# A change to a kernel

A Trainium2 kernel in Tile. Each change is traced through the code before it is run; then its result is given, and at the end why.

## The inputs

From the reference program:

~~~python
kernel_name = 'mk_hybrid_d2_jaxref_r8_9a4760'
~~~

The reference program's inputs, by name, type and shape:

~~~text
L0_attn_a_x: float32 [2, 512, 512]
L0_attn_a_Wq_d: float32 [512, 12]
L0_attn_a_bq_d: float32 [12]
L0_attn_a_W_qk: float32 [12, 128]
L0_attn_a_b_qk: float32 [128]
L0_attn_a_Wkv_d: float32 [512, 4]
L0_attn_a_bkv_d: float32 [4]
L0_attn_a_Wv_u: float32 [4, 512]
L0_attn_a_bv_u: float32 [512]
L0_attn_a_Wo: float32 [512, 512]
L0_attn_a_bo: float32 [512]
L0_attn_b_Wq: float32 [4096, 512]
L0_attn_b_Wkr: float32 [512, 512]
L0_attn_b_Wdk: float32 [512, 512]
L0_attn_b_Wupk: float32 [512, 512]
L0_attn_b_Wupv: float32 [1024, 512]
L0_attn_b_Wo: float32 [512, 4096]
L0_ffn_weight: float32 [512, 512]
L0_ffn_bias: float32 [512]
L0_ffn_lora_A: float32 [3, 16, 512]
L0_ffn_lora_B: float32 [3, 512, 16]
L0_ffn_lora_start_indices: int32 [4]
L1_attn_a_wq_a: float32 [192, 512]
L1_attn_a_q_norm_w: float32 [192]
L1_attn_a_wq_b: float32 [6144, 192]
L1_attn_a_wkv_a: float32 [128, 512]
L1_attn_a_kv_norm_w: float32 [64]
L1_attn_a_wkv_b: float32 [8192, 64]
L1_attn_a_wo: float32 [512, 4096]
L1_attn_b_qkv_w: float32 [512, 1536]
L1_attn_b_qkv_b: float32 [1536]
L1_attn_b_out_w: float32 [512, 512]
L1_attn_b_out_b: float32 [512]
L1_ffn_W_base: float32 [512, 512]
L1_ffn_b_base: float32 [512]
L1_ffn_W_router: float32 [8, 512]
L1_ffn_A: float32 [8, 16, 512]
L1_ffn_B: float32 [8, 512, 16]
~~~

## The kernel

This version passes the check below. Parts that the changes do not touch are left out, as marked.

~~~python
from contextlib import ExitStack
import numpy as np
import concourse.bass as bass
import concourse.tile as tile
from concourse import mybir
from concourse._compat import with_exitstack
from concourse.masks import make_identity
F32 = mybir.dt.float32
I32 = mybir.dt.int32
AF = mybir.ActivationFunctionType
ALU = mybir.AluOpType
AX = mybir.AxisListType
B, S, D = 2, 512, 512
P = 128
NT = S // P
KC = D // P
NTILES = B * NT
H = 32
class Block:
    def __init__(self, ctx, tc, x, out):
# ... lines 21 to 23 left out
        pool = lambda name, bufs, **kw: ctx.enter_context(tc.tile_pool(name=name, bufs=bufs, **kw))
        self.const = pool("const", 1)
        self.w = pool("w", 2)
        self.work = pool("work", 2)
        self.small = pool("small", 6)
        self.psum = pool("psum", 2, space=bass.MemoryType.PSUM)
        self.turns = 0
        self.x = []
        for t in range(NTILES):
            xt = self.const.tile([P, D], F32, tag=f"x{t}", name=f"x{t}")
            nc.sync.dma_start(out=xt, in_=x[t])
            self.x.append(xt)
        self.xT = [
            self.const.tile([P, KC, S], F32, tag=f"xT{b}", name=f"xT{b}") for b in range(B)
        ]
        self.ident = self.const.tile([P, P], F32, tag="ident", name="ident")
# ... lines 40 to 54 stand in the diff
        return t
    def load_row(self, src, width, tag, parts=P, dtype=F32):
        t = self.w.tile([parts, width], dtype, tag=tag, name=tag, bufs=1)
        self.nc.sync.dma_start(out=t, in_=src.broadcast_to([parts, width]))
        return t
    def bank(self, tag, bufs):
        return self.psum.tile([P, 512], F32, tag=tag, name=tag, bufs=bufs)
    def proj(self):
        return self.bank("pj", 2)
    def tr(self):
        return self.bank("tp", 2)
    def sc(self):
        return self.bank("sc", 3)
    def av(self):
        return self.bank("av", 1)
    def turn(self):
        self.turns = (self.turns + 1) % 8
        tag, bufs = (
            ("sc", 3), ("pj", 2), ("tp", 2), ("sc", 3), ("pj", 2), ("tp", 2), ("sc", 3), ("av", 1)
        )[self.turns]
        return self.bank(tag, bufs)
    def sm(self, width, tag):
        return self.small.tile([P, width], F32, tag=tag, name=tag)
    def chain(self, out, pairs):
        for i, (lhsT, rhs) in enumerate(pairs):
            self.nc.tensor.matmul(out, lhsT, rhs, start=(i == 0), stop=(i == len(pairs) - 1))
    def layernorm(self, t):
        nc = self.nc
        stats = self.sm(6, "ln_stats")
        nc.vector.bn_stats(stats, self.x[t])
        mv = self.sm(2, "ln_mv")
        nc.vector.bn_aggr(mv, stats)
        rstd = self.inv_sqrt(mv[:, 1:2], 1.0, 1e-5)
        xn = self.work.tile([P, D], F32, tag="xn", name="xn")
        nc.vector.tensor_scalar(xn, self.x[t], mv[:, 0:1], rstd, ALU.subtract, ALU.mult)
        tp = self.tr()
        for c in range(KC):
            nc.tensor.transpose(tp[:, bass.ts(c, P)], xn[:, bass.ts(c, P)], self.ident)
        nc.scalar.copy(
            self.xT[t // NT][:, :, bass.ts(t % NT, P)], tp.rearrange("p (c q) -> p c q", c=KC)
        )
    def inv_sqrt(self, v, scale, eps):
        ve = self.sm(1, "ve")
        self.nc.vector.tensor_scalar(ve, v, scale, eps, ALU.mult, ALU.add)
        r = self.sm(1, "rstd")
        self.nc.gpsimd.tensor_tensor(r, ve, self.mhalf, ALU.pow)
        return r
    def layernorm_all(self):
        for t in range(NTILES):
            self.layernorm(t)
    def add_bias(self, bias):
        for t in range(NTILES):
# ... lines 107 to 123 stand in the diff
            row = probs[:, qt, :kv]
            nc.scalar.activation(row, ps[:, :kv], AF.Exp, bias=nmax, scale=1.0, accum_out=total)
            inv = self.sm(1, "inv")
# ... lines 127 to 137 stand in the diff
                    tp[:, bass.ts(qt, P)], probs[:, qt, bass.ts(kc, P)], self.ident
                )
# ... lines 140 to 152 stand in the diff
        due = []
        for u in range(-1, n + 1):
            pieces = [due.pop(0)] if due else []
            for j in range(NT):
                for m, (kind, g) in enumerate(
                    ((0, 0), (1, 1), (0, 2), (1, 3), (0, 1), (1, 0), (0, 3), (1, 2))
                    if j
                    else ((0, 0), (0, 1), (0, 2), (0, 3), (1, 0), (1, 1), (1, 2), (1, 3))
                ):
                    if kind == 0 and u + 1 < n:
                        score(u + 1, j, g)
                    if kind == 1 and 0 <= u < n:
                        transposed(u, j, g)
                if pieces and j < 3:
                    of, done = pieces[0]
                    if done < len(after):
                        after[done](of)
                        pieces[0] = (of, done + 1)
            for of, done in pieces:
                for f in after[done:]:
                    f(of)
            if 0 <= u < n:
                values(u)
                due.append((u, 0))
            if u + 1 < n:
                maxima(u + 1)
    @staticmethod
    def run_units(units):
        prev, hook = None, None
        for front, back, after in units:
            state = front()
            if hook:
                hook()
            hook = None
            if prev:
                prev[0](prev[1])
                hook = prev[2]
            prev = (back, state, after)
        if hook:
            hook()
        prev[0](prev[1])
        if prev[2]:
            prev[2]()
def attn_latent_small(k, a):
    nc, tc = k.nc, k.tc
    with ExitStack() as ctx:
        lp = ctx.enter_context(tc.tile_pool(name="a", bufs=2))
        one = lambda shape, tag: lp.tile(shape, F32, tag=tag, name=tag, bufs=1)
# ... lines 201 to 210 left out
        wo = k.load(a["a_wo"], [P, KC, D], "w8", 5)
        bo = k.load_row(a["a_bo"], D, "bias")
        spare = 4
        nm = []
# ... lines 215 to 218 left out
        keys, qs, vals = [], [], []
        def prepare(b):
# ... lines 221 to 233 left out
            for t in range(8):
                g = t % 4
                rows = slice(32 * g, 32 * g + 32)
# ... lines 237 to 267 left out
        ps = k.proj()
# ... lines 269 to 273 left out
        ps = k.proj()
# ... lines 275 to 279 left out
        qm, probs, sums, ctxs = {}, {}, {}, {}
        rows = [slice(32 * g, 32 * g + 32) for g in range(4)]
        def score(u, qt, g):
            b, half, i = quartets[u]
            ps = k.turn()
            nc.tensor.matmul(
                ps,
                qs[b][rows[g], 4 * half + i, bass.ts(qt, P)],
                keys[b][rows[g]],
                start=True,
                stop=True,
            )
            at = 32 * g + spare
            nc.vector.tensor_reduce(
                nm[u % 2][:, qt, at : at + 1], ps, AX.X, ALU.max, negate=True
            )
        def maxima(u):
            b, half, i = quartets[u]
            tp = k.turn()
            for qt in range(NT):
                nc.tensor.transpose(tp[:, bass.ts(qt, P)], nm[u % 2][:, qt], k.ident)
            t = lp.tile([P, S], F32, tag="qm", name="qm")
            nc.vector.tensor_tensor(t, tp, qs[b][:, 4 * half + i], ALU.add)
            qm[u] = t
        def transposed(u, kc, g):
            b, half, i = quartets[u]
            if (u, kc) not in probs:
                tag, bufs = (("probs", 2), ("pT", 2), ("w8", 5))[(4 * u + kc) % 3]
                pool = k.w if tag == "w8" else k.work
                probs[u, kc] = pool.tile([P, 4, S], F32, tag=tag, name="pt", bufs=bufs)
            ps = k.turn()
            nc.tensor.matmul(
                ps, keys[b][rows[g], bass.ts(kc, P)], qm[u][rows[g]], start=True, stop=True
            )
            nc.scalar.activation(probs[u, kc][:, g], ps, AF.Exp)
        def values(u):
            b, half, i = quartets[u]
            acc = k.turn()
            for kc in range(NT):
                pt = probs.pop((u, kc))
                for g in range(4):
                    nc.tensor.matmul(
                        acc[rows[g]],
                        vals[b][:, kc, i],
                        pt[:, g],
                        start=(kc == 0),
                        stop=(kc == NT - 1),
                    )
            if i == 0:
                sums[b, half] = one([P, S], "raw")
                nc.scalar.copy(sums[b, half], acc)
            else:
                nc.vector.tensor_tensor(sums[b, half], acc, sums[b, half], ALU.add)
        def divide(u):
            b, half, i = quartets[u]
            if i < 3:
                return
            raw = sums[b, half]
            tp = k.turn()
            for qt in range(NT):
                nc.tensor.transpose(tp[:, bass.ts(qt, P)], raw[:, bass.ts(qt, P)], k.ident)
            part = tp.rearrange("p (n s) -> p n s", s=32)[:, :, 0:20].rearrange(
                "p n (i e) -> p n i e", e=5
            )
            inv = k.small.tile([P, 16, 4], F32, tag="inv_all", name="inv_all")
            nc.vector.reciprocal(inv, part[:, :, :, 4])
            if half == 0:
                ctxs[b] = one([P, 2, 16, 4, 4], "ctx")
            nc.vector.tensor_tensor(
                ctxs[b][:, half],
                part[:, :, :, 0:4],
                inv.unsqueeze(3).broadcast_to([P, 16, 4, 4]),
                ALU.mult,
            )
# ... lines 354 to 361 left out
        def project(u):
# ... lines 363 to 366 left out
            tp = k.turn()
            for t in range(NT):
                nc.tensor.transpose(tp[:, bass.ts(t, P)], flat[:, t], k.ident)
            ctxT = one([P, S], "ctxT")
# ... lines 371 to 375 left out
        with tc.manual_schedule(engines={mybir.EngineType.PE}):
# ... lines 377 to 379 left out
def ffn_lora(k, a):
    nc, tc = k.nc, k.tc
    with ExitStack() as ctx:
        lp = ctx.enter_context(tc.tile_pool(name="f0", bufs=2))
# ... lines 384 to 388 left out
        rows = k.load(a["c_lora"], [48, 3], "c_lora", 1)
# ... lines 390 to 392 left out
        for b in range(B):
# ... lines 394 to 396 left out
            both = lp.tile([48, 2], F32, tag="both", name="both")
# ... lines 398 to 415 left out
def attn_gqa(k, a):
    nc, tc = k.nc, k.tc
    G, J = 8, 4
    with ExitStack() as ctx:
        lp = ctx.enter_context(tc.tile_pool(name="b", bufs=2))
        one = lambda shape, tag: lp.tile(shape, F32, tag=tag, name=tag, bufs=1)
        wdk = k.load(a["b_wdk"], [P, KC, D], "w8", 5)
        tables = {}
# ... lines 424 to 426 left out
        def load(g):
            return dict(
                wq=k.load(a["b_wq"][g], [P, KC, J * P], "w8", 5),
                wo=k.load(a["b_wo"][g], [P, J, D], "w8", 5),
                wkr=k.load(a["b_wkr"][g], [P, KC, P], "w3", 6),
                wupk=k.load(a["b_wupk"][g], [P, KC, P], "w3", 6),
                wupv=k.load(a["b_wupv"][g], [P, KC, P], "w3", 6),
            )
# ... lines 435 to 444 left out
        def rope(ps, kind, out):
            cos, sin = tables["cos" + kind], tables["sin" + kind]
            t1 = lp.tile([P, S], F32, tag="t1", name="t1")
            t2 = lp.tile([P, S], F32, tag="t2", name="t2")
            nc.vector.tensor_tensor(t1, ps, cos, ALU.mult)
            nc.vector.tensor_tensor(t2[0:64], ps[64:128], sin[64:128], ALU.mult)
            nc.vector.tensor_tensor(t2[64:128], ps[0:64], sin[0:64], ALU.mult)
            nc.gpsimd.tensor_tensor(out, t1, t2, ALU.add)
        def prepare(w):
            kT, v = [], []
            for b in range(B):
                ps = k.proj()
                k.chain(
                    ps,
                    [(w["wkr"][:, c], k.xT[b][:, c]) for c in range(KC)]
                    + [(w["wupk"][:, c], ckvT[b][:, c]) for c in range(KC)],
                )
                kt = lp.tile([P, S], F32, tag=f"kT{b}", name=f"kT{b}")
                rope(ps, "k", kt)
                kT.append(kt)
                ps = k.proj()
                for t in range(NT):
                    k.chain(
                        ps[:, bass.ts(t, P)],
                        [(ckvT[b][:, c, bass.ts(t, P)], w["wupv"][:, c]) for c in range(KC)],
                    )
                vt = lp.tile([P, NT, P], F32, tag=f"v{b}", name=f"v{b}")
                nc.scalar.copy(vt.rearrange("p t d -> p (t d)"), ps)
                v.append(vt)
            return kT, v
        ctxs = {}
        def unit(w, kT, v, g, b, j):
            def front():
                ps = k.proj()
# ... lines 479 to 490 stand in the diff
                    ps = k.proj()
                    k.chain(ps, [(ctxs[b][:, i, bass.ts(t, P)], w["wo"][:, i]) for i in range(J)])
                    k.add_to_x(b * NT + t, ps)
            return front, back, after if j == J - 1 else None
        def units():
            nonlocal w
            for g in range(G):
                now = w
                if g + 1 < G:
                    w = load(g + 1)
                kT, v = prepare(now)
                for b in range(B):
                    for j in range(J):
                        yield unit(now, kT, v, g, b, j)
        k.run_units(units())
def attn_mla(k, a):
    nc, tc = k.nc, k.tc
    G, J = 8, 4
    QL, KL = 192, 64
    scale = float(1.0 / np.sqrt(np.float32(192)))
    with ExitStack() as ctx:
        lp = ctx.enter_context(tc.tile_pool(name="m", bufs=2))
        one = lambda shape, tag: lp.tile(shape, F32, tag=tag, name=tag, bufs=1)
        wa = k.load(a["m_wa"], [P, KC, QL + KL + 64], "w8", 5)
        nw = k.load_row(a["m_nw"], QL + KL, "m_nw")
        cosq, sinq = one([P, S], "cosq"), one([P, S], "sinq")
        nc.sync.dma_start(out=cosq[64:128], in_=a["c_m_cosq"])
        nc.sync.dma_start(out=sinq[64:128], in_=a["c_m_sinq"])
        cosk, sink = one([P, NT, 32], "cosk"), one([P, NT, 32], "sink")
        nc.sync.dma_start(out=cosk, in_=a["c_m_cosk"])
        nc.sync.dma_start(out=sink, in_=a["c_m_sink"])
        def load(g):
            w = dict(
                qn=k.load(a["m_wqn"][g], [P, J, QL], "w3", 6),
                wk=k.load(a["m_wk"][g], [P, J, KL], "w3", 6),
                wv=k.load(a["m_wv"][g], [P, J, KL], "w3", 6),
                wo=k.load(a["m_wo"][g], [P, J, D], "w8", 5),
                q0=lp.tile([P, J, P], F32, tag="q0", name="q0"),
                q1=lp.tile([64, J, P], F32, tag="q1", name="q1"),
            )
            nc.sync.dma_start(out=w["q0"][:, :, 64:128], in_=a["m_wpe0"][g])
            nc.sync.dma_start(out=w["q1"][:, :, 64:128], in_=a["m_wpe1"][g])
            return w
# ... lines 534 to 537 left out
        kT = [one([P, S], f"kT{b}") for b in range(B)]
        vals = [one([P, NT, KL], f"vals{b}") for b in range(B)]
        for t in range(NTILES):
            b, tt = divmod(t, NT)
# ... lines 542 to 556 left out
            t1 = lp.tile([P, 4, 32], F32, tag="kr", name="kr")
# ... lines 558 to 563 left out
            tp = k.tr()
# ... lines 565 to 570 left out
        def prepare(w):
# ... lines 572 to 576 left out
            nc.vector.tensor_copy(
                w["q0"][:, :, 0:KL], ps[:, : J * KL].rearrange("p (j c) -> p j c", j=J)
            )
            ps = k.proj()
            for j in range(J):
                nc.tensor.matmul(
                    ps[:64, bass.ts(j, KL)], w["qn"][:, j, P:QL], w["wk"][:, j], start=True, stop=True
# ... lines 584 to 588 left out
            for pair in range(J // 2):
                ps = k.proj()
                for e in range(2):
                    j = 2 * pair + e
                    nc.tensor.matmul(
                        ps[64 * e : 64 * e + 64], w["wv"][:, j], w["wo"][:, j], start=True, stop=True
                    )
                nc.scalar.copy(m[:, pair], ps)
            return m
        accs, ctxs = {}, {}
        def unit(w, m, b, j):
            pair, e = divmod(j, 2)
            def front():
                ps = k.proj()
                k.chain(ps, [(w["q0"][:, j], lat0[b]), (w["q1"][:, j], lat1[b])])
                q = lp.tile([P, S], F32, tag="q", name="q")
                t1 = lp.tile([P, S], F32, tag="t1", name="t1")
                t2 = lp.tile([P, S], F32, tag="t2", name="t2")
                nc.scalar.mul(q[0:64], ps[0:64], scale)
                pe = slice(64, 128)
                nc.vector.tensor_tensor(t1[pe], ps[pe], cosq[pe], ALU.mult)
# ... lines 610 to 624 stand in the diff
                for t in range(NT):
                    ps = k.proj()
                    k.chain(ps, [(ctxs[b][:, i, bass.ts(t, P)], m[:, i]) for i in range(J // 2)])
                    k.add_to_x(b * NT + t, ps)
            return front, back, after if j == J - 1 else None
        def units():
            nonlocal w
            for g in range(G):
                now = w
                if g + 1 < G:
                    w = load(g + 1)
                m = prepare(now)
                for b in range(B):
                    for j in range(J):
                        yield unit(now, m, b, j)
        k.run_units(units())
def ffn_moe(k, a, last=False):
    nc, tc = k.nc, k.tc
    E, R = 8, 16
    with ExitStack() as ctx:
        lp = ctx.enter_context(tc.tile_pool(name="f1", bufs=3))
        w = k.load(a["f1_w"], [P, KC, D], "w8", 5)
        war = k.load(a["f1_ar"], [P, KC, E * R + E], "w3", 6)
        wb = k.load(a["f1_b"], [P, D], "w3", 6)
# ... lines 649 to 652 left out
        def best(p, name):
            top = k.sm(1, name)
            nc.vector.tensor_reduce(top, p, AX.X, ALU.max)
            cand = lp.tile([P, E], F32, tag="cand", name="cand")
            nc.vector.scalar_tensor_tensor(cand, p, top, order, ALU.is_equal, ALU.mult)
            first = k.sm(1, "first")
# ... lines 659 to 662 left out
        def front(t):
# ... lines 664 to 675 left out
            both = k.sm(1, "both")
            nc.vector.tensor_tensor(both, p1, p2, ALU.add)
            inv = k.sm(1, "inv")
            nc.vector.reciprocal(inv, both)
            c1 = lp.tile([P, E], F32, tag="c1", name="c1")
            nc.vector.tensor_scalar(c1, hot1, p1, None, ALU.mult)
            c2 = lp.tile([P, E], F32, tag="c2", name="c2")
            nc.vector.scalar_tensor_tensor(c2, hot2, p2, c1, ALU.mult, ALU.add)
            comb = lp.tile([P, E], F32, tag="comb", name="comb")
            nc.vector.tensor_scalar(comb, c2, inv, 2.0, ALU.mult, ALU.mult)
            hw = lp.tile([P, E, R], F32, tag="hw", name="hw")
            nc.vector.tensor_tensor(
                hw,
                ps[:, : E * R].rearrange("p (e r) -> p e r", e=E),
                comb.unsqueeze(2).broadcast_to([P, E, R]),
                ALU.mult,
            )
            return hw
        def back(t, hw):
            b, cols = t // NT, bass.ts(t % NT, P)
            tp = k.tr()
            nc.tensor.transpose(tp[:, :P], hw.rearrange("p e r -> p (e r)"), k.ident)
            hT = lp.tile([P, P], F32, tag="hT", name="hT")
            nc.scalar.copy(hT, tp[:, :P])
            ps = k.sc()
            k.chain(ps, [(k.xT[b][:, c, cols], w[:, c]) for c in range(KC)] + [(hT, wb)])
            k.add_to_x(t, ps)
            if last:
                nc.sync.dma_start(out=k.out[t], in_=k.x[t])
        prev = None
        for t in range(NTILES):
            hw = front(t)
            if prev is not None:
# ... lines 709 to 718 stand in the diff
        wq = k.load(a["h_wq"], [P, KC, D], "w8", 5)
        wk = k.load(a["h_wk"], [P, KC, D], "w8", 5)
        wv = k.load(a["h_wv"], [P, KC, D], "w8", 5)
        wo = k.load(a["h_wo"], [P, T, D], "w8", 5)
        bq = k.load(a["h_bq"], [P, T], "h_bq", 1)
        bk = k.load(a["h_bk"], [P, T], "h_bk", 1)
# ... lines 725 to 811 stand in the diff
    attn_latent_small(k, a)
    ffn_lora(k, a)
# ... lines 814 to 821 stand in the diff
def _constants():
    p = np.arange(P)
    f = np.float32
    c = {}
    c["c_own"] = (
        np.arange(H)[None, None, :] == (np.arange(KC)[None, :, None] * 8 + p[:, None, None] // 16)
# ... lines 828 to 834 stand in the diff
            turn[m + 8, m] = -1.0
        else:
            turn[m - 8, m] = 1.0
    c["c_turn"] = turn
    pos = np.arange(S, dtype=f)
    inv = (1.0 / 10000.0 ** (np.arange(0, 128, 2, dtype=f) / f(128))).astype(f)
    ang = np.outer(pos, inv).astype(f)
    cos = np.concatenate([np.cos(ang), np.cos(ang)], -1).T
    sin = np.concatenate([np.sin(ang), -np.sin(ang)], -1).T
    scale = f(1.0) / np.sqrt(f(128))
    rot = (np.arange(64) < 32)[:, None]
    rot = np.concatenate([rot, rot])
    c["c_b_cosq"], c["c_b_sinq"] = cos * scale, sin * scale
    c["c_b_cosk"], c["c_b_sink"] = np.where(rot, cos, f(1)), np.where(rot, sin, f(0))
    inv = (1.0 / 10000.0 ** (np.arange(0, 64, 2, dtype=f) / f(64))).astype(f)
    ang = np.outer(pos, inv).astype(f)
    cos, sin = np.cos(ang), np.sin(ang)
    scale = f(1.0) / np.sqrt(f(192))
    c["c_m_cosq"] = np.concatenate([cos, cos], -1).T * scale
    c["c_m_sinq"] = np.concatenate([sin, -sin], -1).T * scale
    c["c_m_cosk"] = cos.reshape(NT, P, 32).transpose(1, 0, 2)
    c["c_m_sink"] = sin.reshape(NT, P, 32).transpose(1, 0, 2)
    inv = (1.0 / 10000.0 ** (np.arange(0, 8, dtype=f) / f(8))).astype(f)
    ang = np.outer(pos, inv).astype(f)
    cos, sin = np.tile(np.cos(ang), (1, 16)).T, np.tile(np.sin(ang), (1, 16)).T
    c["c_h_cos"], c["c_h_sin"] = cos, sin
    return {n: np.ascontiguousarray(v, dtype=f) for n, v in c.items()}
def _layout(i):
    o = {}
    o["x"] = i["L0_attn_a_x"].reshape(NTILES, P, D)
    wide = lambda w, n: np.pad(w, ((0, 0), (0, 32 - n)))
    wide = lambda w, n: np.pad(w, ((0, 0), (0, 32 - n)))
    wide = lambda w, n: np.pad(w, ((0, 0), (0, 32 - n)))
# ... lines 868 to 870 left out
    spare = np.zeros(28, np.float32)
    spare[0] = 1.0
# ... lines 873 to 888 left out
    heads = lambda w, n: w.reshape(n, w.shape[0] // n, w.shape[1])
    groups = lambda w: w.transpose(0, 2, 1).reshape(8, KC, P, -1).transpose(0, 2, 1, 3)
    o["b_wdk"] = _kmajor(i["L0_attn_b_Wdk"].T)
    o["b_wq"] = groups(heads(i["L0_attn_b_Wq"], 8))
    for name, at, src in (("b_wkr", 0, "L0_attn_b_Wkr"), ("b_wupk", 32, "L0_attn_b_Wupk")):
        w = heads(i[src], 8)
        pad = np.zeros((8, P, D), w.dtype)
        pad[:, at : at + 32] = w[:, :32]
        pad[:, at + 64 : at + 96] = w[:, 32:]
        o[name] = groups(pad)
    o["b_wupv"] = groups(heads(i["L0_attn_b_Wupv"], 8))
    o["b_wo"] = i["L0_attn_b_Wo"].T.reshape(8, 4, P, D).transpose(0, 2, 1, 3)
# ... lines 901 to 904 left out
    o["m_wa"] = _kmajor(
        np.concatenate([i["L1_attn_a_wq_a"], wkva[:64], deal(wkva[64:], 0)]).T
    )
    o["m_nw"] = np.concatenate([i["L1_attn_a_q_norm_w"], i["L1_attn_a_kv_norm_w"]]).reshape(1, 256)
    wqb = i["L1_attn_a_wq_b"].reshape(8, 4, 192, 192)
    o["m_wqn"] = wqb[:, :, :128].transpose(0, 2, 1, 3)
    wpe = deal(wqb[:, :, 128:], 2).transpose(0, 3, 1, 2)
    o["m_wpe0"], o["m_wpe1"] = wpe[:, :128], wpe[:, 128:]
    wkvb = i["L1_attn_a_wkv_b"].reshape(8, 4, 256, 64)
    o["m_wk"] = wkvb[:, :, :128].transpose(0, 2, 1, 3)
    o["m_wv"] = wkvb[:, :, 128:].transpose(0, 2, 1, 3)
    o["m_wo"] = i["L1_attn_a_wo"].T.reshape(8, 4, P, D).transpose(0, 2, 1, 3)
    o["f1_w"] = _kmajor(i["L1_ffn_W_base"].T)
    o["f1_ar"] = _kmajor(np.concatenate([i["L1_ffn_A"].reshape(P, D), i["L1_ffn_W_router"]]).T)
    o["f1_b"] = i["L1_ffn_B"].transpose(0, 2, 1).reshape(P, D)
    o["f1_bias"] = i["L1_ffn_b_base"].reshape(1, D)
    wqkv, bqkv = i["L1_attn_b_qkv_w"], i["L1_attn_b_qkv_b"]
    for n, name in enumerate("qkv"):
# ... lines 923 to 928 stand in the diff
    return o
def kernel(**inputs):
    import concourse.bacc as bacc
    from concourse.bass_utils import run_bass_kernel_spmd
    inputs = {n: np.asarray(v) for n, v in inputs.items()}
    arrays = {n: np.ascontiguousarray(v) for n, v in _layout(inputs).items()}
    arrays |= _constants()
    nc = bacc.Bacc("TRN2", target_bir_lowering=False, num_devices=1)
    aps = {
        n: nc.dram_tensor(f"in_{n}", v.shape, mybir.dt.from_np(v.dtype), kind="ExternalInput").ap()
        for n, v in arrays.items()
    }
# ... lines 941 to 944 left out
    return r.results[0]["out_0"].reshape(B, S, D)
~~~

## The check

Each version is built for the chip and then run in the instruction-level simulator with its race detector on. The run must end, and the outputs must be finite and agree with the reference within bounds. A version can fail by a data race, a semaphore race, a deadlock, NaN or inf, wrong values, a read of memory that it has not written, or a refusal by the build. The simulator fills memory that was never written with NaN and refuses most reads of bytes that still belong to an earlier tile. Tile gives a tile its slot at its first write; tiles of one tag take their slots in the order in which the code first writes them, while other ready work may be reordered; a deadlock over slots is found when the kernel is built.

## Change 1, to the kernel above

~~~diff
--- before.py
+++ after.py
@@ -40,15 +40,12 @@
         make_identity(nc, self.ident)
         self.mhalf = self.const.tile([P, 1], F32, tag="mhalf", name="mhalf")
         nc.gpsimd.memset(self.mhalf, -0.5)
-        self.masks = {}
-        for name, value, width in (("where", -1e30, P), ("add", -66504.0, S)):
-            m = self.const.tile([P, width], F32, tag=f"mask_{name}", name=f"mask_{name}")
-            nc.gpsimd.memset(m, 0.0)
-            nc.gpsimd.affine_select(
-                out=m, in_=m, compare_op=ALU.is_ge, fill=value, base=0,
-                pattern=[[-1, width]], channel_multiplier=1,
-            )
-            self.masks[name] = m
+        self.mask = self.const.tile([P, S], F32, tag="mask", name="mask")
+        nc.gpsimd.memset(self.mask, 0.0)
+        nc.gpsimd.affine_select(
+            out=self.mask, in_=self.mask, compare_op=ALU.is_ge, fill=-1e30, base=S - P,
+            pattern=[[-1, S]], channel_multiplier=1,
+        )
     def load(self, src, shape, tag, bufs=None, dtype=F32):
         t = self.w.tile(shape, dtype, tag=tag, name=tag, bufs=bufs)
         self.nc.sync.dma_start(out=t, in_=src)
@@ -107,17 +104,16 @@
             self.nc.gpsimd.tensor_tensor(self.x[t], self.x[t], bias, ALU.add)
     def add_to_x(self, t, ps):
         self.nc.vector.tensor_tensor(self.x[t], ps, self.x[t], ALU.add)
-    def softmax(self, qk, mask):
+    def softmax(self, qk):
         nc = self.nc
         probs = self.work.tile([P, NT, S], F32, tag="probs", name="probs")
         for qt in range(NT):
-            kv = (qt + 1) * P if mask == "where" else S
+            kv = (qt + 1) * P
             ps = self.sc()
             lhsT, rhs = qk(qt, kv)
             nc.tensor.matmul(ps[:, :kv], lhsT, rhs, start=True, stop=True)
-            if mask:
-                part = ps[:, qt * P : kv]
-                nc.vector.tensor_tensor(part, part, self.masks[mask][:, : kv - qt * P], ALU.add)
+            part = ps[:, qt * P : kv]
+            nc.vector.tensor_tensor(part, part, self.mask[:, S - P :], ALU.add)
             nmax = self.sm(1, "nmax")
             nc.vector.tensor_reduce(nmax, ps[:, :kv], AX.X, ALU.max, negate=True)
             total = self.sm(1, "total")
@@ -127,11 +123,11 @@
             nc.vector.reciprocal(inv, total)
             nc.gpsimd.tensor_scalar(row, row, inv, 1.0, ALU.mult, ALU.mult)
         return probs
-    def attend(self, probs, values, out, causal, first=True, last=True):
+    def attend(self, probs, values, out):
         nc = self.nc
         pT = self.work.tile([P, NT, S], F32, tag="pT", name="pT")
         for kc in range(NT):
-            q0 = kc if causal else 0
+            q0 = kc
             tp = self.tr()
             for qt in range(q0, NT):
                 nc.tensor.transpose(
@@ -140,13 +136,9 @@
             copy = nc.scalar.copy if kc % 2 else nc.vector.tensor_copy
             copy(pT[:, kc, q0 * P :], tp[:, q0 * P :])
         for kc in range(NT):
-            q0 = kc * P if causal else 0
+            q0 = kc * P
             nc.tensor.matmul(
-                out[:, q0:],
-                values(kc),
-                pT[:, kc, q0:],
-                start=(first and kc == 0),
-                stop=(last and kc == NT - 1),
+                out[:, q0:], values(kc), pT[:, kc, q0:], start=(kc == 0), stop=(kc == NT - 1)
             )
     @staticmethod
     def run_quartets(n, score, maxima, transposed, values, after):
@@ -479,12 +471,12 @@
                 k.chain(ps, [(w["wq"][:, c, bass.ts(j, P)], k.xT[b][:, c]) for c in range(KC)])
                 q = lp.tile([P, S], F32, tag="q", name="q")
                 rope(ps, "q", q)
-                return k.softmax(lambda qt, kv: (q[:, bass.ts(qt, P)], kT[b][:, :kv]), "where")
+                return k.softmax(lambda qt, kv: (q[:, bass.ts(qt, P)], kT[b][:, :kv]))
             def back(probs):
                 if j == 0:
                     ctxs[b] = lp.tile([P, J, S], F32, tag="ctxT", name="ctxT")
                 av = k.av()
-                k.attend(probs, lambda kc: v[b][:, kc], av, True)
+                k.attend(probs, lambda kc: v[b][:, kc], av)
                 nc.scalar.copy(ctxs[b][:, j], av)
             def after():
                 for t in range(NT):
@@ -610,15 +602,13 @@
                 nc.vector.tensor_tensor(t2[64:96], ps[96:128], sinq[96:128], ALU.mult)
                 nc.vector.tensor_tensor(t2[96:128], ps[64:96], sinq[64:96], ALU.mult)
                 nc.gpsimd.tensor_tensor(q[pe], t1[pe], t2[pe], ALU.add)
-                return k.softmax(lambda qt, kv: (q[:, bass.ts(qt, P)], kT[b][:, :kv]), "where")
+                return k.softmax(lambda qt, kv: (q[:, bass.ts(qt, P)], kT[b][:, :kv]))
             def back(probs):
                 if j == 0:
                     ctxs[b] = lp.tile([P, J // 2, S], F32, tag="ctxT", name="ctxT")
                 if e == 0:
                     accs[b] = k.av()
-                k.attend(
-                    probs, lambda kc: vals[b][:, kc], accs[b][64 * e : 64 * e + 64], True
-                )
+                k.attend(probs, lambda kc: vals[b][:, kc], accs[b][64 * e : 64 * e + 64])
                 if e == 1:
                     nc.scalar.copy(ctxs[b][:, pair], accs[b])
             def after():
@@ -709,10 +699,45 @@
                 back(*prev)
             prev = (t, hw)
         back(*prev)
-def attn_mha(k, a):
+def causal_exact(k, a):
+    nc, tc = k.nc, k.tc
+    limit = 16.0 * (33000.0 / 513.0) ** 2
+    with ExitStack() as ctx:
+        lp = ctx.enter_context(tc.tile_pool(name="g", bufs=1))
+        tile_of = lambda shape, tag, dtype=F32: lp.tile(shape, dtype, tag=tag, name=tag)
+        ones = tile_of([P, 1], "g_ones")
+        nc.gpsimd.memset(ones, 1.0)
+        norms = []
+        for n in "qk":
+            w = k.load(a["h_w" + n], [P, KC, D], "w8", 5)
+            row = tile_of([1, D], "g_b" + n)
+            nc.sync.dma_start(out=row, in_=a["h_r" + n])
+            sq = k.work.tile([P, KC, D], F32, tag="pT", name="sq")
+            nc.gpsimd.tensor_tensor(sq, w, w, ALU.mult)
+            ps = k.proj()
+            k.chain(ps[:1], [(ones, sq[:, c]) for c in range(KC)])
+            nc.vector.tensor_tensor(row, row, row, ALU.mult)
+            nc.vector.tensor_tensor(row, ps[:1], row, ALU.add)
+            norm = tile_of([1, H], "g_n" + n)
+            nc.vector.tensor_reduce(
+                norm, row.rearrange("p (h d) -> p h d", h=H), AX.X, ALU.add
+            )
+            norms.append(norm)
+        both = tile_of([1, H], "g_both")
+        nc.vector.tensor_tensor(both, norms[0], norms[1], ALU.mult)
+        below = tile_of([1, H], "g_below")
+        nc.vector.tensor_scalar(below, both, limit, None, ALU.is_lt)
+        every = tile_of([1, 1], "g_every")
+        nc.vector.tensor_reduce(every, below, AX.X, ALU.min)
+        flag = k.const.tile([1, 1], I32, tag="g_flag", name="g_flag")
+        nc.vector.tensor_copy(flag, every)
+        return nc.values_load(flag[0:1, 0:1], min_val=0, max_val=1)
+def attn_mha(k, a, exact):
     nc, tc = k.nc, k.tc
     T = 4
     scale = 0.25
+    spare = 16
+    masked = -66504.0 / scale
     with ExitStack() as ctx:
         lp = ctx.enter_context(tc.tile_pool(name="h", bufs=2))
         one = lambda shape, tag: lp.tile(shape, F32, tag=tag, name=tag, bufs=1)
@@ -725,87 +750,173 @@
         bv = k.load_row(a["h_bv"], D, "h_bv")
         bo = k.load_row(a["h_bo"], D, "bias")
         turn = k.load(a["c_turn"], [P, P], "w3", 6)
-        parity = k.load(a["c_parity"], [P, 2], "c_parity", 1)
-        tables = {}
-        for n in ("cos", "sin"):
-            tables[n] = one([P, S], n)
-            nc.sync.dma_start(out=tables[n], in_=a["c_h_" + n])
+        column = k.load(a["c_spare"], [P, 1], "c_spare", 1)
+        tables = {n: k.load(a["c_h_" + n], [P, S], "w3", 6) for n in ("cos", "sin")}
+        q = one([P, 8, S], "qs")
+        nc.gpsimd.memset(q, 0.0)
+        kk = one([P, 8, S], "ks")
+        nc.gpsimd.tensor_copy(
+            kk.rearrange("p t s -> p (t s)"), column.broadcast_to([P, 8 * S])
+        )
+        v = one([P, NT * H * 17 + 32], "vs")
+        nc.gpsimd.memset(v, 1.0)
+        v_of = lambda kc, head: v[:, (kc * H + head) * 17 : (kc * H + head) * 17 + 32]
+        nm = []
+        for i in range(2):
+            m = one([P, NT, P], f"nm{i}")
+            nc.gpsimd.memset(m, 0.0)
+            nm.append(m)
+        rows = [slice(32 * g, 32 * g + 32) for g in range(4)]
         k.layernorm_all()
         k.add_bias(bo)
         def rotated(b, w, bias, tt, out):
             ps = k.proj()
             k.chain(ps, [(w[:, c, bass.ts(tt, P)], k.xT[b][:, c]) for c in range(KC)])
-            y = lp.tile([P, S], F32, tag="y", name="y")
+            y = k.work.tile([P, S], F32, tag="xn", name="y")
             nc.scalar.activation(y, ps, AF.Identity, bias=bias[:, tt : tt + 1], scale=1.0)
             ps = k.proj()
             nc.tensor.matmul(ps, turn, y, start=True, stop=True)
-            t2 = lp.tile([P, S], F32, tag="t2", name="t2")
+            t2 = lp.tile([P, S], F32, tag="qm", name="t2")
             nc.vector.tensor_tensor(t2, ps, tables["sin"], ALU.mult)
-            nc.gpsimd.tensor_tensor(out, y, tables["cos"], ALU.mult)
-            nc.gpsimd.tensor_tensor(out, out, t2, ALU.add)
-        def values(b):
-            v = lp.tile([P, NT, H, 32], F32, tag="v", name="v")
-            nc.gpsimd.memset(v, 0.0)
+            nc.gpsimd.tensor_tensor(y, y, tables["cos"], ALU.mult)
+            nc.gpsimd.tensor_tensor(y, y, t2, ALU.add)
+            for n in range(8):
+                nc.sync.dma_start(
+                    out=out[32 * (n % 4) : 32 * (n % 4) + 16, 2 * tt + n // 4],
+                    in_=y[16 * n : 16 * n + 16],
+                )
+        def prepare(b):
+            for tt in range(T):
+                rotated(b, wq, bq, tt, q)
+                rotated(b, wk, bk, tt, kk)
             for t in range(NT):
-                ps = k.proj()
+                ps = k.sc()
                 k.chain(ps, [(k.xT[b][:, c, bass.ts(t, P)], wv[:, c]) for c in range(KC)])
-                for e in range(2):
-                    pick = lambda z: z.rearrange("p (n e d) -> p n e d", e=2, d=16)[:, :, e]
-                    nc.vector.tensor_tensor(
-                        v[:, t].rearrange("p (n e) s -> p n e s", e=2)[:, :, e, 16 * e : 16 * e + 16],
-                        pick(ps),
-                        pick(bv),
-                        ALU.add,
+                nc.vector.tensor_tensor(
+                    v[:, t * H * 17 : (t + 1) * H * 17].rearrange("p (h d) -> p h d", d=17)[:, :, 0:16],
+                    ps.rearrange("p (h d) -> p h d", d=16),
+                    bv.rearrange("p (h d) -> p h d", d=16),
+                    ALU.add,
+                )
+        def core(b, causal):
+            qm, probs, raws = {}, {}, {}
+            ctxt = lp.tile([P, NT, D], F32, tag="ctx", name="ctx", bufs=1)
+            if not causal:
+                wide = S + (NT - 1) * P
+                add = lp.tile([P, wide], F32, tag="add", name="add", bufs=1)
+                addT = lp.tile([P, wide], F32, tag="addT", name="addT", bufs=1)
+                for m, sign in ((add, 1), (addT, -1)):
+                    nc.gpsimd.memset(m, 0.0)
+                    nc.gpsimd.affine_select(
+                        out=m, in_=m, compare_op=ALU.is_ge, fill=masked,
+                        base=sign * (S - P), pattern=[[-sign, wide]],
+                        channel_multiplier=sign,
                     )
-            return v
-        def heads(b, tt):
-            q = lp.tile([P, S], F32, tag="q", name="q")
-            rotated(b, wq, bq, tt, q)
-            kr = lp.tile([P, S], F32, tag="kr", name="kr")
-            rotated(b, wk, bk, tt, kr)
-            kk = lp.tile([P, 2, S], F32, tag="kk", name="kk")
-            for e in range(2):
-                nc.gpsimd.tensor_scalar(
-                    kk[:, e], kr, parity[:, e : e + 1], scale, ALU.mult, ALU.mult
-                )
-            return q, kk
-        accs, ctxs = {}, {}
-        def unit(b, tt, n, q, kk, v):
-            g, e = divmod(n, 2)
-            rows = slice(32 * g, 32 * g + 32)
-            def front():
-                return k.softmax(
-                    lambda qt, kv: (q[rows, bass.ts(qt, P)], kk[rows, e, :kv]), "add"
-                )
-            def back(probs):
-                if tt == 0 and n == 0:
-                    ctxs[b] = one([P, T, S], "ctxT")
-                if n == 0:
-                    accs[b] = k.av()
-                k.attend(
-                    probs,
-                    lambda kc: v[:, kc, 8 * tt + n],
-                    accs[b][rows],
-                    False,
-                    first=(e == 0),
-                    last=(e == 1),
-                )
-                if n == 7:
-                    nc.scalar.copy(ctxs[b][:, tt], accs[b])
-            def after():
+            def score(u, qt, g):
+                kv = (qt + 1) * P if causal else S
+                ps = k.turn()
+                nc.tensor.matmul(
+                    ps[:, :kv],
+                    q[rows[g], u, bass.ts(qt, P)],
+                    kk[rows[g], u, :kv],
+                    start=True,
+                    stop=True,
+                )
+                at = 32 * g + spare
+                lo = S - (qt + 1) * P
+                mask = k.mask if causal else add
+                nc.vector.tensor_tensor_reduce(
+                    out=ps[:, :kv],
+                    in0=ps[:, :kv],
+                    in1=mask[:, lo : lo + kv],
+                    op0=ALU.add,
+                    op1=ALU.max,
+                    scale=1.0,
+                    scalar=-3e38,
+                    accum_out=nm[u % 2][:, qt, at : at + 1],
+                )
+            def maxima(u):
+                tp = k.turn()
+                for qt in range(NT):
+                    nc.tensor.transpose(tp[:, bass.ts(qt, P)], nm[u % 2][:, qt], k.ident)
+                t = lp.tile([P, S], F32, tag="qm", name="qm")
+                nc.vector.tensor_tensor(t, tp, q[:, u], ALU.add)
+                qm[u] = t
+            def transposed(u, kc, g):
+                if (u, kc) not in probs:
+                    tag = ("probs", "pT")[kc % 2]
+                    probs[u, kc] = [k.work.tile([P, 4, S], F32, tag=tag, name="pt"), 0]
+                pt = probs[u, kc][0]
+                lo = kc * P if causal else 0
+                ps = k.turn()
+                nc.tensor.matmul(
+                    ps[:, lo:],
+                    kk[rows[g], u, bass.ts(kc, P)],
+                    qm[u][rows[g], lo:],
+                    start=True,
+                    stop=True,
+                )
+                if not causal:
+                    at = S - P - kc * P
+                    nc.vector.tensor_tensor(ps, ps, addT[:, at : at + S], ALU.add)
+                nc.scalar.activation(pt[:, g, lo:], ps[:, lo:], AF.Exp, scale=scale)
+                probs[u, kc][1] += 1
+                if causal and probs[u, kc][1] == 4:
+                    diag = pt[:, :, lo : lo + P]
+                    nc.gpsimd.affine_select(
+                        out=diag, in_=diag, compare_op=ALU.is_ge, fill=0.0, base=0,
+                        pattern=[[0, 4], [1, P]], channel_multiplier=-1,
+                    )
+            def values(u):
+                acc = k.turn()
+                for kc in range(NT):
+                    pt = probs.pop((u, kc))[0]
+                    lo = kc * P if causal else 0
+                    for g in range(4):
+                        nc.tensor.matmul(
+                            acc[rows[g], lo:],
+                            v_of(kc, 4 * u + g),
+                            pt[:, g, lo:],
+                            start=(kc == 0),
+                            stop=(kc == NT - 1),
+                        )
+                raws[u] = lp.tile([P, S], F32, tag="raw", name="raw")
+                nc.scalar.copy(raws[u], acc)
+            def divide(u):
+                raw = raws.pop(u)
+                tp = k.turn()
+                for qt in range(NT):
+                    nc.tensor.transpose(tp[:, bass.ts(qt, P)], raw[:, bass.ts(qt, P)], k.ident)
+                part = tp.rearrange("p (t g e) -> p t g e", g=4, e=32)
+                inv = k.sm(16, "inv_all").rearrange("p (t g) -> p t g", g=4)
+                nc.vector.reciprocal(inv, part[:, :, :, spare])
+                nc.vector.tensor_tensor(
+                    ctxt[:, :, 64 * u : 64 * u + 64].rearrange("p t (g d) -> p t g d", g=4),
+                    part[:, :, :, 0:16],
+                    inv.unsqueeze(3).broadcast_to([P, NT, 4, 16]),
+                    ALU.mult,
+                )
+            with tc.manual_schedule(engines={mybir.EngineType.PE}):
+                k.run_quartets(8, score, maxima, transposed, values, [divide])
+            ctxT = k.work.tile([P, T, S], F32, tag="probs", name="ctxT", bufs=2)
+            for c in range(T):
+                tp = k.turn()
                 for t in range(NT):
-                    ps = k.proj()
-                    k.chain(ps, [(ctxs[b][:, i, bass.ts(t, P)], wo[:, i]) for i in range(T)])
-                    k.add_to_x(b * NT + t, ps)
-            return front, back, after if (tt, n) == (T - 1, 7) else None
-        def units():
-            for b in range(B):
-                v = values(b)
-                for tt in range(T):
-                    q, kk = heads(b, tt)
-                    for n in range(8):
-                        yield unit(b, tt, n, q, kk, v)
-        k.run_units(units())
+                    nc.tensor.transpose(
+                        tp[:, bass.ts(t, P)], ctxt[:, t, bass.ts(c, P)], k.ident
+                    )
+                copy = nc.scalar.copy if c % 2 else nc.vector.tensor_copy
+                copy(ctxT[:, c], tp)
+            for t in range(NT):
+                ps = k.turn()
+                k.chain(ps, [(ctxT[:, i, bass.ts(t, P)], wo[:, i]) for i in range(T)])
+                k.add_to_x(b * NT + t, ps)
+        for b in range(B):
+            prepare(b)
+            with tc.If(exact != 0) as branch:
+                core(b, True)
+            with branch.Else():
+                core(b, False)
 @with_exitstack
 def kernel_body(ctx: ExitStack, tc: tile.TileContext, a: dict, out: bass.AP):
     k = Block(ctx, tc, a["x"], out)
@@ -814,8 +925,9 @@
     attn_gqa(k, a)
     ffn_lora(k, a)
     attn_mla(k, a)
+    exact = causal_exact(k, a)
     ffn_moe(k, a)
-    attn_mha(k, a)
+    attn_mha(k, a, exact)
     ffn_moe(k, a, last=True)
 def _kmajor(w):
     return w.reshape(-1, P, w.shape[-1]).transpose(1, 0, 2)
@@ -828,7 +940,7 @@
     ).astype(f)
     c["c_lora"] = (np.arange(48)[:, None] // 16 == np.arange(3)).astype(f)
     c["c_order"] = (8.0 - np.arange(8, dtype=f))[None, :]
-    c["c_parity"] = ((p[:, None] // 16) % 2 == np.arange(2)).astype(f)
+    c["c_spare"] = -(p[:, None] % 32 == 16).astype(f)
     turn = np.zeros((P, P), f)
     for m in range(P):
         if m % 16 < 8:
@@ -923,6 +1035,8 @@
         o["h_w" + name] = _kmajor(wqkv[:, n * D : (n + 1) * D])
     o["h_bq"] = bqkv[:D].reshape(KC, P).T
     o["h_bk"] = bqkv[D : 2 * D].reshape(KC, P).T
+    o["h_rq"] = bqkv[:D].reshape(1, D)
+    o["h_rk"] = bqkv[D : 2 * D].reshape(1, D)
     o["h_bv"] = bqkv[2 * D :].reshape(1, D)
     o["h_wo"] = _kmajor(i["L1_attn_b_out_w"])
     o["h_bo"] = i["L1_attn_b_out_b"].reshape(1, D)
~~~

### Trace

1. The diff, hunk by hunk.
- Init: one `mask` [P, S] with `base=S - P` replaces two masks.
- `softmax`, `attend`: always causal, `softmax` reading `mask[:, S - P :]`.
- gqa and mla calls lose their arguments.
- New `causal_exact`: pool "g", tags "w8", "pT", "pj", flag in `const`.
- `attn_mha`: new `q`, `kk`, `v`, `nm`, `column`; tables move to "w3"; `rotated` scatters by DMA; `core` uses `k.turn()`, "probs", "pT", "qm", "raw", "ctx", "add", "addT", inside `tc.If`/`Else`.
- Body calls `causal_exact`; `c_spare` replaces `c_parity`; `h_rq`, `h_rk` added.

2. Mask. `affine_select` keeps 0 where 384 + p − j ≥ 0. Columns 384 + j' keep where p ≥ j', the old "where" mask. gqa and mla used "where", `True`, and default `first`/`last`, so their instructions are unchanged.

3. Branch. The flag is 1 when every head's product of squared norms lies below about 66,200. The input scales are not printed. Both branches have to be followed.

4. Operands of the score. `rotated` sends `y[16n:16n+16]` to rows 32(n%4)..+16 of slot 2tt + n//4. Head 8tt + n therefore has u = 2tt + n//4, g = n%4, so head = 4u + g, matching `v_of(kc, 4 * u + g)`. `q` is memset to 0, so its rows 16..31 of each group are 0. `kk` is first filled from `column`: −1 on row 32g + 16, 0 on the other spare rows. In `score`, q's row 16 is 0, so `ps` is the raw q·k.

5. Maxima. `accum_out` writes the masked maximum, not negated, into column 32g + 16 of `nm[u % 2][:, qt]`; other columns stay 0 from the memset. For qt = 0, lo = 384, kv = 128; for qt = 3, lo = 0, kv = 512, kept where 384 + p ≥ j. Both are causal. `maxima` transposes, so row 32g + 16 of `qm` holds +max for each query. In `transposed` that row meets −1, giving s − max, and `scale=scale` gives exp(0.25(s − max)). The signs agree.

6. Which entries pass through Exp in the causal branch? For kc, the matmul covers queries lo..511 against keys kc·128..+128. Queries beyond lo + 127 see all these keys, so s − max ≤ 0. The diagonal block also holds keys after the query, which the maximum excluded. There s − max can be positive, and Exp runs before `affine_select` zeroes those entries (kept where j − p ≥ 0, correct). fp32 overflow needs 0.25(s − max) > 88.7, a raw gap above 355. The guard only bounds scores near the 66504 fill, so it does not exclude this. With layernormed x and weights scaled near 1/√512, raw scores over 16 dimensions have a spread near 4, far from 355. This is possible only for large weights; the scales are not printed.

7. Causal against additive. The old code added −66504 to scaled scores of later keys. While score gaps stay well under that, those keys get probability exactly 0, the same as the causal form. In the `Else` branch, `add[:, lo : lo + 512]` ends at most at 896 = `wide`. `addT` keeps where −384 − p + j ≥ 0; with j = 384 − 128kc + query this is query ≥ 128kc + p. `masked` × 0.25 restores −66504. Both forms agree with the old one.

8. Values. `v` is memset to 1.0 and `prepare` writes columns 0:16 of each 17, so column 16 stays 1 and gives the denominator at row 32g + 16. The last window starts at 127·17 = 2159 and ends at 2191, within 2208. Rows 17..31 hold finite, unused sums. `pt[:, g, lo:]` is exactly what the activation wrote.

9. Accumulation in `acc`. The Trainium skill's page "PSUM — Partial Sum Buffer" states that a first matmul clears written-bits over the bank only in the quadrants it writes. Each g writes its own quadrant with `start` at kc = 0, covering all 512 columns; kc = 1..3 add onto columns 128.., 256.., 384... The four groups are independent. Row-tile matmuls in `score` and `transposed` each take a new `k.turn()` tile.

10. Probs slots. Is there a slot cycle? `tag = ("probs", "pT")[kc % 2]`, two slots each, gives four slots for the four tiles of unit u: kc 0, 2 in "probs", kc 1, 3 in "pT". All four are released by `values(u)`, issued at the end of trip u, before `transposed(u+1, 0, 0)` in trip u + 1. PE order: the matmul of `transposed(u+1)` follows the `values(u)` matmuls, so the Exp waiting for a slot waits on earlier PE work only. `ctxT` takes "probs" after `values(7)`.

11. Other tags. "qm" (2 slots): `qm[u+1]` is written at the end of trip u, after the last read of `qm[u]`. `t2` shares the tag outside the branch and dies in `rotated`. `raws[u]` is read by `divide(u)` at j = 0 of trip u + 1, and `divide(7)` runs in trip 8. "w3" holds `turn`, cos, sin: 3 of 6, unchanged size 2 KiB. "w8" holds four of 5; the two in `causal_exact` are freed by the squaring. Each turned bank is consumed right after its producer; `acc` is one tile through `values`.

12. SBUF, pool "h", per partition: q 16,384; kk 16,384; v 8,832; nm 4,096; qm 4,096; raw 4,096; ctx 8,192; add and addT 7,168. Sum 69,248 bytes. Shared: const about 34.5 KiB (equal mask size less 512), w8 40 KiB, w3 at least 12.75 KiB (`war` 2,176 × 6), rows about 7 KiB, work 36 KiB, small about 3.75 KiB. That is about 134 + 68 = 202 KiB against roughly 208. Loads in left-out lines may add tags, so the total cannot be closed.

13. Engine legality. GpSimd touches only SBUF (`kk`, `v`, `y`, `diag`, `sq` and others). `tensor_tensor_reduce` has one PSUM input and writes fp32 in place, as does the `addT` add. `row + ps[:1]` has one PSUM input. The DMAs are SBUF to SBUF. The page "DVE: scalar operands, raw-bit mode, write accounting and state across instructions" warns that accumulator state is hidden from access patterns; here each reduce seeds with `scalar=-3e38` and writes an fp32 result within the one call. On `manual_schedule` inside `tc.If`, and banks turned across the branch, the Trainium skill does not say.

14. Second batch. `prepare(1)` rewrites data rows of `q`, `kk`, `v` after `core(0)` has read them; these are tracked tile accesses, and the spare rows and ones persist. `nm` columns are rewritten before each `maxima`.

15. Weighing. No fault certain on every schedule was found. Possible ones, in order met: a build refusal over SBUF space or the branch, then overflow in Exp for large weights. The riskiest new access is the unmasked diagonal of `pt`, closed by `affine_select(out=diag, ... fill=0.0)` before `values` reads it. The version is expected to pass.

Verdict before the run: it passes the check (chance of passing: 60 in 100).

### Result

The version passed the check. It also gave the right result on a Trainium2 chip.

## Why change 1 passed

A near version deadlocked:

~~~text
DeadlockException: Deadlock detected!
Tile pt_16233 (needed by I-16032, BassTileConditionalBlock from kernel.py::919) is waiting for a slot of tag 'w8' of pool 'w' (bufs=5); only 4 of that tag's slots are held (by w8_15670, w8_15672, w8_15674, w8_15676), but this control-flow block can't start until as many are free as its body uses.
If the tiles on a line above must be live at the same time, raise bufs= for their tag or give some of them another tag.
  line 1059, in kernel: with tile.TileContext(nc) as tc:
~~~

From that version to this one:

~~~diff
--- before.py
+++ after.py
@@ -845,9 +845,6 @@
             def transposed(u, kc, g):
                 if (u, kc) not in probs:
-                    tag, bufs = (
-                        ("probs", 2), ("pT", 2), ("probs", 2), ("pT", 2), ("w8", 5)
-                    )[(4 * u + kc) % 5]
-                    pool = k.w if tag == "w8" else k.work
-                    probs[u, kc] = [pool.tile([P, 4, S], F32, tag=tag, name="pt", bufs=bufs), 0]
+                    tag = ("probs", "pT")[kc % 2]
+                    probs[u, kc] = [k.work.tile([P, 4, S], F32, tag=tag, name="pt"), 0]
                 pt = probs[u, kc][0]
                 lo = kc * P if causal else 0
~~~

The place most open to failure is slot supply inside the conditional block. `core` runs under `with tc.If(exact != 0) as branch:`, and the message gives the deciding reason: this control-flow block can't start until as many of tag 'w8's slots are free as its body uses.

The near version sent every fifth probs tile to `("w8", 5)` through `(4 * u + kc) % 5`. Over u = 0..7 the index runs 0..31, so six tiles (4, 9, 14, 19, 24, 29) took that tag. Four "w8" slots were held, likely by `wq`, `wk`, `wv`, `wo`; the message names them only as w8_15670 to w8_15676. `wo` is read at the end of the body and the other three by `prepare(1)`, so none is released first. One slot was free, too few for the body, and `pt_16233` waited.

`attn_latent_small` borrows "w8" the same way, but it loads only one weight, `wo`, under that tag, and its printed schedule stands outside any `tc.If`, so the block-entry rule does not apply to it.

The line `tag = ("probs", "pT")[kc % 2]` keeps the body off "w8". No tile of those two tags is live at entry. A unit's four tiles fill the four slots, and `values(u)` reads them all before `transposed(u + 1, ...)` is issued.

The trace in hindsight. Step 10 decided it: four slots for four tiles, released by `values(u)`. It tested the cycle inside the body but never the rule at block entry, which the message supplies; step 11 counted four of five "w8" slots without drawing on it.

Step 11 is false in "unchanged size 2 KiB": `war` is 4 × 136 × 4 = 2,176 bytes, the figure step 12 uses, and `qn` is 4 × 192 × 4 = 3,072. Six slots of that size take 18 KiB, so step 12's total, built on 12.75 KiB for "w3", is about 5 KiB low for that tag. Step 13's "The DMAs are SBUF to SBUF" holds for the scatter in `rotated` only; `causal_exact` loads `row` from DRAM.

Steps 3 and 6 rested on unprinted input scales, step 12 on left-out loads. The result settles SBUF space and that `manual_schedule` builds inside the branch, and shows that Exp overflow did no harm for these inputs. Which branch executed is not shown.

To carry over. When a change moves a body inside `tc.If`, list every pool tag the body allocates and count the slots of that tag still held at entry by tiles read inside or after the block. A tag mostly filled by long-lived weights can keep the block from starting when it is borrowed there, unless as many of its slots are free as the body uses.
